# A change to a kernel

A Trainium2 kernel in raw Bass. Each change is traced through the code before it is run; then its result is given, and at the end why.

## The inputs

From the reference program:

~~~python
kernel_name = 'mk_decoder_postln_d1_seqx_r4_ef0be5'
~~~

The reference program's inputs, by name, type and shape:

~~~text
x: float32 [4, 512, 256]
ctx_768: float32 [4, 64, 192]
L0_attn_Wq: float32 [256, 256]
L0_attn_bq: float32 [256]
L0_attn_Wk: float32 [256, 256]
L0_attn_bk: float32 [256]
L0_attn_Wv: float32 [256, 256]
L0_attn_bv: float32 [256]
L0_attn_Wo: float32 [256, 256]
L0_attn_bo: float32 [256]
L0_xattn_w_q: float32 [256, 1024]
L0_xattn_w_k: float32 [192, 1024]
L0_xattn_w_v: float32 [192, 1024]
L0_xattn_w_out: float32 [1024, 256]
L0_xattn_b_out: float32 [256]
L0_ffn_Wg: float32 [8, 256]
L0_ffn_W1: float32 [8, 256, 1024]
L0_ffn_b1: float32 [8, 1024]
L0_ffn_W2: float32 [8, 1024, 256]
L0_ffn_b2: float32 [8, 256]
~~~

## The kernel

This version passes the check below. Parts that the changes do not touch are left out, as marked.

~~~python
import concourse.bass as bass
from concourse import mybir
from contextlib import ExitStack
F32 = mybir.dt.float32
F16 = mybir.dt.float16
I32 = mybir.dt.int32
U32 = mybir.dt.uint32
ALU = mybir.AluOpType
ACT = mybir.ActivationFunctionType
AX = mybir.AxisListType
NB, S, D = 4, 512, 256
T = NB * S
NQ = S // 128
NT = T // 128
DC = D // 128
H, HD = 16, 16
PAIRS = H // 2
GROUPS = H // 4
XH, XD, KV, DCOND = 16, 64, 64, 192
XA = XH * XD
NE, FF = 8, 1024
FM = FF // 128
SLOTS = 256
TILES = (2 * T + NE * (SLOTS - 1)) // SLOTS
HALVES = SLOTS // 128
EPS = 1e-5
WS = 64.0
XS = 16.0
QS = 4.0
# ... lines 30 to 41 left out
UNITS = GROUPS * NQ
# ... lines 43 to 45 left out
def prepare_steps():
    second = project_steps(1)
    steps = project_steps(0) + [("cT", 0), ("cT", 1), ("W", 0), ("W", 1)] + second[0:2]
# ... lines 49 to 51 left out
    first, last, m = 6, 6 + 16 + 6 + 30, 0
    for at, (kind, n, k) in enumerate(work):
# ... lines 54 to 60 left out
def alpha_steps():
    steps, n = [("s", 0), ("s", 1)], 0
    for u in range(UNITS):
# ... lines 64 to 78 left out
        if u == UNITS - 2:
            steps.append(("cx", 0))
        n = upto
    return steps + [("ct", GROUPS - 1), ("mT", 0), ("mT", 1)]
PREPARE = prepare_steps()
ALPHA = alpha_steps()
PROJECT, MAXIMA = ("xT", "q", "v"), ("m", "mT")
BETA = [("xT", 0), ("cx", 1), ("xT", 1), ("o", 0), ("o", 1), ("q", 0), ("q", 1), ("q", 2), ("q", 3), ("xa", 0),
# ... lines 87 to 95 stand in the diff
    with eng.Fori(0, LOOP) as i:
# ... lines 97 to 103 stand in the diff
    def __init__(self, steps, kinds, banks, full, empty, start):
        self.steps, self.kinds = steps, kinds
        self.banks, self.full, self.empty, self.start = banks, full, empty, start
    def uses(self, i):
        return [step for step in self.steps(i) if step[0] in self.kinds]
    def at(self, i, kind, n):
        use, k = self.uses(i).index((kind, n)), len(self.banks)
        if isinstance(i, int):
            use += sum(len(self.uses(None if j < LOOP else j)) for j in range(i))
            return use % k, use // k + self.start
        assert len(self.uses(i)) % k == 0
        return use % k, i * (len(self.uses(i)) // k) + use // k + self.start
# ... lines 116 to 120 left out
class Projection:
# ... lines 122 to 124 left out
        slot, value = self.g.at(i, "xT", n)
# ... lines 126 to 132 left out
    def pe_q(self, pe, i, n):
        if n % 4 == 0:
            for c in range(2):
                slot, value = self.g.at(i, "xT", n // 4 * 2 + c)
                pe.wait_ge(self.g.empty[slot], value + 1)
        slot, value = self.g.at(i, "q", n)
        pe.wait_ge(self.g.empty[slot], value)
        w, m, w_hl, xT = n % 4 // 2, n % 2, self.k["w_hl"], self.k["xT"]
        three(self.nc, self.g.banks[slot][:, :], lambda hl, c: w_hl[:, hl, w, c, m * 128:m * 128 + 128],
              lambda hl, c: xT[:, hl, c, :], DC).then_inc(self.g.full[slot], 1)
    def pe_v(self, pe, i, n):
        slot, value = self.g.at(i, "v", n)
        pe.wait_ge(self.g.empty[slot], value)
        w_hl, xT = self.k["w_hl"], self.k["xT"]
# ... lines 147 to 151 left out
    def act_x(self, act, i, n):
        slot, value = self.g.at(i, "xT", n)
        act.wait_ge(self.g.full[slot], value + 1)
        self.nc.scalar.activation(self.k["xT"][:, 0, n % 2, :], self.g.banks[slot][:, :], ACT.Copy,
                                  scale=XS).then_inc(self.s["hi_done"], 1)
    def act_q(self, act, i, n, before):
        qf = self.k["qf"]
        slot, value = self.g.at(i, "q", n)
        act.wait_ge(self.g.full[slot], value + 1)
        positive(act, self.s["qlo_done"], before + max(n - 1, 0))
        self.nc.scalar.activation(qf[:, n % 2, :], self.g.banks[slot][:, :], ACT.Identity,
                                  bias=self.k["qk_bias"][:, n % 4 // 2, n % 2:n % 2 + 1],
                                  scale=QS / (WS * XS) * (HD ** -0.5 if n % 4 < 2 else 1.0)
                                  ).then_inc(self.g.empty[slot], 1)
    def dve_x(self, dve, i, n):
        slot, _ = self.g.at(i, "xT", n)
        xT = self.k["xT"]
# ... lines 169 to 172 left out
        slot, value = self.g.at(i, "v", n)
# ... lines 174 to 180 left out
        slot, value = self.g.at(i, "q", n)
# ... lines 182 to 195 left out
        for hl in range(2):
# ... lines 197 to 199 left out
    def sp_stack(self, sp, b, qs, ks, done):
        rows = self.k["dram"]["qk"][bass.ds(b * 4 * D, 4 * D), :].rearrange(
            "(l t p r d) s -> l t r d p s", l=2, t=2, r=2, d=HD)
        for t, (dst, parts) in enumerate(((qs, (0, 0, 1)), (ks, (0, 1, 0)))):
            for par in range(2):
                for n, hl in enumerate(parts):
                    row = 64 * par + n * HD
                    sp.dma_start(dst[row:row + HD, :, :], rows[hl, t, par, :, :, :]).then_inc(done, 16)
def three(nc, out, left, right, n):
    for k in range(n):
        for m, (a, b) in enumerate(((0, 0), (0, 1), (1, 0))):
            last = nc.tensor.matmul(out, left(a, k), right(b, k), start=(k == 0 and m == 0),
                                    stop=(k == n - 1 and m == 2))
    return last
# ... lines 214 to 219 left out
        last = nc.tensor.matmul(bank[:, (n + 1) * wide - 128:(n + 1) * wide], k["ident16"][:, :], k["causal"][:, :],
                                start=False, stop=True)
# ... lines 222 to 227 left out
def prepare_block(nc, ctx, dram, keep):
    def sb(name, shape, dt=F32):
        return ctx.enter_context(nc.sbuf_tensor(name, shape, dt))
    def sem(name):
        return ctx.enter_context(nc.semaphore(name))
    ident, ident16, causal = keep["ident"], keep["ident16"], keep["causal"]
    w_hl, qk_bias, b_rows, power = keep["w_hl"], keep["qk_bias"], keep["b_rows"], keep["power"]
    w_f = sb("w_f", [128, 4, DC, D])
    wq_f = sb("wq_f", [128, DC, XA])
    wqT = sb("wqT", [128, 2, PAIRS, D], F16)
    wkv = sb("wkv", [128, 2, XA])
    wkv2 = sb("wkv2", [128, 2, XA])
    wout_f = sb("wout_f", [128, PAIRS, D])
# ... lines 241 to 246 stand in the diff
    stage = sb("stage", [128, 4, 2, 1024], F16)
    stage_f = w_f[:, :, :, :].rearrange("p w c n -> p (w c n)").rearrange("p (t n) -> p t n", t=2)
    R = [ctx.enter_context(nc.psum_tensor(f"prR{i}", [128, 2, 512], F32)) for i in range(2)]
    G = [ctx.enter_context(nc.psum_tensor(f"prG{i}", [128, 512], F32)) for i in range(4)]
    r = Slots(lambda _: PREPARE, R_KINDS, R, [sem(f"pr_full{i}") for i in range(2)], [sem(f"pr_empty{i}") for i in range(2)], 0)
    g = Slots(lambda _: PREPARE, G_KINDS, G, [sem(f"pg_full{i}") for i in range(4)], [sem(f"pg_empty{i}") for i in range(4)], 0)
    HIS = [step for step in PREPARE if step[0] in ("xT", "W", "kv", "A", "VW")]
# ... lines 254 to 258 left out
    wkv_in = [sem(f"wkv_in{i}") for i in range(2)]
    b_in, r_in, c_in, wq_in, wo_in = sem("b_in"), sem("r_in"), sem("c_in"), sem("wq_in"), sem("wo_in")
# ... lines 261 to 266 stand in the diff
    project = Projection(nc, keep, g, hi_count, s)
    PIECES = [step for step in PREPARE if step[0] in ("A", "VW")]
    def piece(row, par):
        return row.rearrange("p (b x r k) -> p r x b k", b=NB, r=2, x=2)[:, par, :, :, :]
    def diagonal(n, hl, par):
# ... lines 272 to 279 left out
    def _(sp):
# ... lines 281 to 283 left out
        def store(pieces):
            for kind, m in pieces:
# ... lines 286 to 288 left out
                else:
                    slot, value = r.at(0, kind, m)
                    sp.wait_ge(r.empty[slot], value + 1)
                if kind == "A":
# ... lines 293 to 295 left out
                    src = stage[:, n % 4, :, :].rearrange("p l (b n) -> p l b n", b=NB)
                else:
# ... lines 298 to 300 left out
                    src = stage[:, n % 4, :, :].rearrange("p l (h n) -> p l h n", h=1)
                for hl in range(2):
                    sp.dma_start(dst[:, hl, :, :], src[:, hl, :, :]).then_inc(staged[n % 4], 16)
# ... lines 304 to 312 left out
            sp.dma_start(wkv[:, n, :], dram[w][0:128, :]).then_inc(wkv_in[n], 16)
            sp.dma_start(wkv2[0:DCOND - 128, n, :], dram[w][128:DCOND, :]).then_inc(wkv_in[n], 16)
# ... lines 315 to 320 stand in the diff
        tokens(1, keep["x_tok"], s["x_in"])
        sp.wait_ge(s["qlo_done"], 4)
# ... lines 323 to 326 left out
        slot, value = g.at(0, "xT", 3)
# ... lines 328 to 333 left out
        before = PREPARE.index(("mT", 1))
        store([step for step in PIECES if PREPARE.index(step) < before])
        for n in range(2):
            slot, value = g.at(0, "mT", n)
            sp.wait_ge(g.empty[slot], value + 1)
# ... lines 339 to 344 left out
        store([step for step in PIECES if PREPARE.index(step) > before])
        sp.wait_ge(next_in, 12 * 16)
# ... lines 347 to 352 stand in the diff
    def _(pool):
        P = nc.gpsimd
        P.memset(ident[:, :], 0.0).then_inc(const_step, 1)
        P.memset(causal[:, :], 0.0).then_inc(const_step, 1)
        pool.wait_ge(const_step, 2)
        P.affine_select(out=ident[:, :], in_=ident[:, :], compare_op=ALU.not_equal, fill=1.0, base=0,
# ... lines 359 to 362 left out
        P.tensor_copy(ident16[:, :], ident[:, :]).then_inc(consts, 1)
# ... lines 364 to 373 left out
        for n in range(2):
            slot, value = g.at(0, "v", n)
            pool.wait_ge(g.empty[slot], value + 1)
# ... lines 377 to 379 left out
        for n in range(2 * NB):
            slot, value = r.at(0, "A", n)
            pool.wait_ge(r.empty[slot], value + 1)
            use = PIECES.index(("A", n))
            P.tensor_tensor(stage[:, use % 4, 1, :], stage_f[:, n % 2, :], stage[:, use % 4, 0, :],
                            ALU.subtract).then_inc(a_lo, 1)
    @block.scalar
    def _(act):
        A = nc.scalar
        def hi(out, bank, kind, n, scale):
            slot, value = r.at(0, kind, n)
            act.wait_ge(r.full[slot], value + 1)
            A.activation(out, bank(R[slot]), ACT.Copy, scale=scale).then_inc(hi_done, 1)
        for kind, n in PREPARE:
            if kind == "xT":
                project.act_x(act, 0, n)
                if n == 1:
                    for w in range(2):
                        act.wait_ge(w_in[w], 2 * 16)
                        A.activation(w_hl[:, 0, 2 * w:2 * w + 2, :, :].rearrange("p w c n -> p (w c n)"),
                                     w_f[:, 2 * w:2 * w + 2, :, :].rearrange("p w c n -> p (w c n)"), ACT.Copy,
                                     scale=WS).then_inc(w_hi, 1)
# ... lines 402 to 404 left out
            elif kind == "cT":
# ... lines 406 to 408 left out
                A.activation(cT[0:rows, n, :], G[slot][0:rows, 0:NB * KV], ACT.Copy).then_inc(g.empty[slot], 1)
            elif kind == "W":
                hi(wqT[:, 0, n * 4:n * 4 + 4, :].rearrange("p k n -> p (k n)"), lambda b: flat(b[:, :, :]), kind, n, WS)
            elif kind == "kv":
                slot, value = r.at(0, kind, n)
                act.wait_ge(diag_set, 4)
                act.wait_ge(r.full[slot], value + 1)
                for par in range(2):
# ... lines 417 to 422 stand in the diff
                                 scale=WS).then_inc(wout_hi, 1)
            elif kind in ("A", "VW"):
# ... lines 425 to 436 left out
                else:
                    A.activation(stage[:, use % 4, 0, :], flat(R[slot][:, :, :]), ACT.Copy,
                                 scale=1.0 / XS).then_inc(hi_done, 1)
            elif kind == "mT":
                slot, value = g.at(0, kind, n)
                act.wait_ge(g.full[slot], value + 1)
                A.activation(keep["neg_maxT"][:, n * 256:n * 256 + 256], G[slot][0:H, 0:256], ACT.Copy, scale=-1.0
                             ).then_inc(g.empty[slot], 1)
    @block.vector
    def _(dve):
        V = nc.vector
        V.memset(cT[DCOND - 128:, 1, :], 0.0).then_inc(pad_set, 1)
        V.memset(wkv2[DCOND - 128:, :, :], 0.0).then_inc(pad_set, 1)
        for hl in range(2):
            V.memset(v_diag[:, hl, :, :, :, :].rearrange("p k b r n -> p (k b r n)"), 0.0).then_inc(diag_set, 1)
        dve.wait_ge(b_in, 2 * 16)
        V.tensor_scalar(qk_bias[:, 0, :], qk_bias[:, 0, :], QS * HD ** -0.5, None, ALU.mult).then_inc(bias_done, 1)
        V.tensor_scalar(qk_bias[:, 1, :], qk_bias[:, 1, :], QS, None, ALU.mult).then_inc(bias_done, 1)
        def lo(out, bank, high, kind, n, scale):
            slot, _ = r.at(0, kind, n)
            dve.wait_ge(hi_done, hi_count(0, kind, n))
            V.scalar_tensor_tensor(out, bank(R[slot]), scale, high, ALU.mult, ALU.subtract).then_inc(r.empty[slot], 1)
        for kind, n in PREPARE:
            if kind == "xT":
                project.dve_x(dve, 0, n)
                if n == 1:
                    for w in range(2):
                        part = slice(2 * w, 2 * w + 2)
                        dve.wait_ge(w_hi, w + 1)
                        V.scalar_tensor_tensor(w_hl[:, 1, part, :, :].rearrange("p w c n -> p (w c n)"),
                                               w_f[:, part, :, :].rearrange("p w c n -> p (w c n)"), WS,
                                               w_hl[:, 0, part, :, :].rearrange("p w c n -> p (w c n)"),
                                               ALU.mult, ALU.subtract).then_inc(w_lo, 1)
            elif kind == "q":
                project.dve_q(dve, 0, n, n // 4 * 32)
                if n == 1:
                    for hl in range(2):
                        V.memset(k_diag[:, hl, :, :, :].rearrange("p k r n -> p (k r n)"), 0.0).then_inc(diag_set, 1)
# ... lines 475 to 478 left out
            elif kind == "W":
                lo(wqT[:, 1, n * 4:n * 4 + 4, :].rearrange("p k n -> p (k n)"), lambda b: flat(b[:, :, :]),
                   wqT[:, 0, n * 4:n * 4 + 4, :].rearrange("p k n -> p (k n)"), kind, n, WS)
            elif kind == "kv":
                slot, _ = r.at(0, kind, n)
                dve.wait_ge(hi_done, hi_count(0, kind, n))
                for par in range(2):
                    rows, out = diagonal(n, 1, par)
# ... lines 487 to 492 stand in the diff
                                           wout[:, 0, :, :].rearrange("p k n -> p (k n)"),
                                           ALU.mult, ALU.subtract).then_inc(wout_lo, 1)
            elif kind == "VW":
                use = PIECES.index((kind, n))
                lo(stage[:, use % 4, 1, :], lambda b: flat(b[:, :, :]), stage[:, use % 4, 0, :], kind, n, 1.0 / XS)
            elif kind == "m":
                slot, value = g.at(0, kind, n)
                dve.wait_ge(g.full[slot], value + 1)
                reduce_maxima(nc, keep, G[slot], MAXES[n]).then_inc(g.empty[slot], 1)
    @block.tensor
    def _(pe):
        M = nc.tensor
        def opened(slots, kind, n):
            slot, value = slots.at(0, kind, n)
            positive(pe, slots.empty[slot], value)
            return slots.banks[slot], slots.full[slot]
        def read(slots, kind, n):
            slot, value = slots.at(0, kind, n)
            pe.wait_ge(slots.empty[slot], value + 1)
        pe.wait_ge(consts, 1)
        for kind, n in PREPARE:
# ... lines 514 to 598 left out
def attention_block(nc, ctx, dram, keep):
    START = 1
    def sb(name, shape, dt=F32):
        return ctx.enter_context(nc.sbuf_tensor(name, shape, dt))
    def sem(name):
        return ctx.enter_context(nc.semaphore(name))
    ident, w_hl, b_rows, power = keep["ident"], keep["w_hl"], keep["b_rows"], keep["power"]
    x2_all, x_res, v_aug = keep["x2_all"], keep["x_res"], keep["v_aug"]
# ... lines 607 to 628 left out
    G = [ctx.enter_context(nc.psum_tensor(f"G{i}", [128, 512], F32)) for i in range(2)]
# ... lines 630 to 650 left out
    xb_done, x1b_done, x1_ready, x2_ready = sem("xb_done"), sem("x1b_done"), sem("x1_ready"), sem("x2_ready")
# ... lines 652 to 705 left out
        for done, count in ((x_in, LOOP * 16 + START), (xr_in, (NB - 1) * 16 + START),
                            (stack_m, LOOP * 12 * 16 + START), (stack_e, (NB - 1) * 14 * 16 + START),
                            (ax_in, NB * 16), (vw_in, NB * 16)):
# ... lines 709 to 752 left out
    def _(act):
        A = nc.scalar
# ... lines 755 to 758 left out
        def trip(i):
# ... lines 760 to 762 left out
            for n in range(SCORES):
# ... lines 764 to 768 left out
                A.activation(probs[:, n % 4, :, 0:S - 128 * j], R[slot][:, :, 0:S - 128 * j], ACT.Exp,
                             scale=1.0 / (QS * QS)).then_inc(r.empty[slot], 1)
# ... lines 771 to 774 left out
            if later(i, 1):
                act.wait_ge(m_stored, i * 16 + START)
                for n in range(2):
                    slot, value = g.at(i, "mT", n)
                    act.wait_ge(g.full[slot], value + 1)
                    A.activation(keep["neg_maxT"][:, n * 256:n * 256 + 256], G[slot][0:H, 0:256], ACT.Copy,
                                 scale=-1.0).then_inc(g.empty[slot], 1)
# ... lines 782 to 790 left out
            def x_exp(t):
                slot, value = r.at(i, "S", t)
                act.wait_ge(r.empty[slot], value + 1)
                A.activation(e_x[:, t, :], e_x[:, t, :], ACT.Exp,
                             scale=XD ** -0.5 / (WS * XS)).then_inc(e_exp, 1)
# ... lines 796 to 808 left out
    def _(dve):
        V = nc.vector
        STEPS_DVE = GROUPS + 4 + 2 * NQ
        def trip(i):
            count = [0]
            def after(ins):
                count[0] += 1
                ins.then_inc(dve_step, 1)
                dve.wait_ge(dve_step, i * STEPS_DVE + count[0])
            def lo(kind, n, out, slots, bank, high, scale):
                slot, _ = slots.at(i, kind, n)
                dve.wait_ge(hi_done, hi_count(i, kind, n))
                V.scalar_tensor_tensor(out, bank(slots.banks[slot]), scale, high, ALU.mult, ALU.subtract
                                       ).then_inc(slots.empty[slot], 1)
            def normalize(gr):
# ... lines 824 to 827 left out
                V.tensor_tensor(ctx_tok[:, :, gr * 64:gr * 64 + 64].rearrange("p t (h d) -> p t h d", h=4),
                                bank[:, :, :, 0:HD], inv[:, gr, :, :].unsqueeze(3).to_broadcast([128, NQ, 4, HD]),
                                ALU.mult).then_inc(g.empty[slot], 1)
# ... lines 831 to 847 left out
            for kind, n in trip_steps(i):
                if kind == "m":
                    slot, value = g.at(i, kind, n)
                    dve.wait_ge(g.full[slot], value + 1)
                    reduce_maxima(nc, keep, G[slot], MAXES[n]).then_inc(g.empty[slot], 1)
                elif kind == "ct":
                    normalize(n)
                elif kind == "cx":
# ... lines 856 to 861 stand in the diff
                dve.wait_ge(g.full[slot], value + 1)
                V.scalar_tensor_tensor(x1[:, 2 * n:2 * n + 2, :],
                                       G[slot][:, :].rearrange("p (t d) -> p t d", t=2), 1.0 / (WS * XS),
                                       x_res[:, 2 * n:2 * n + 2, :], ALU.mult, ALU.add).then_inc(g.empty[slot], 1)
                dve.wait_ge(g.empty[slot], value + 1)
# ... lines 867 to 874 left out
            def x_shift(t):
# ... lines 876 to 879 left out
                V.tensor_tensor(e_x[:, t, :].rearrange("p (h k) -> p h k", h=XH), s3,
                                xmax[:, t, :].unsqueeze(2).to_broadcast([128, XH, KV]),
                                ALU.subtract).then_inc(r.empty[slot], 1)
# ... lines 883 to 887 left out
            def p_lo(t):
                high = pT[:, t % 2, 0, :, :].rearrange("p k q -> p (k q)")
                slots, kind = turned(t)
                lo(kind, t, pT[:, t % 2, 1, :, :].rearrange("p k q -> p (k q)"), slots, lambda b: flat(b[:, :, :]), high, WS)
            def x_out(t):
                slot, value = g.at(i, "O", t)
                dve.wait_ge(g.full[slot], value + 1)
                V.scalar_tensor_tensor(x2[:, t, :], G[slot][:, 0:D], 1.0 / (WS * WS), x1_b[:, t, :],
                                       ALU.mult, ALU.add).then_inc(g.empty[slot], 1)
                if t % 2 == 1:
                    dve.wait_ge(g.empty[slot], value + 1)
# ... lines 899 to 912 left out
            dve.wait_ge(x2_ready, i * 2 + START)
# ... lines 914 to 919 left out
            scaled(2, x2_all, x2, x2_ready)
            x_out(2)
# ... lines 922 to 928 stand in the diff
        M = nc.tensor
        def trip(i):
            def opened(slots, kind, n):
                slot, value = slots.at(i, kind, n)
                pe.wait_ge(slots.empty[slot], value)
                return slots.banks[slot], slots.full[slot]
            def read(slots, kind, n):
                slot, value = slots.at(i, kind, n)
                pe.wait_ge(slots.empty[slot], value + 1)
# ... lines 938 to 951 left out
            def weigh(u):
                gr, j = u // NQ, u % NQ
                if j == 0:
                    pe.wait_ge(pv_empty[gr % 2], i * 2 + gr // 2 + START)
# ... lines 956 to 961 left out
            def tokens(gr):
                pe.wait_ge(pv_empty[gr % 2], i * 2 + gr // 2 + 1 + START)
# ... lines 964 to 967 left out
            pe.wait_ge(v_copied, i + START)
            pe.wait_ge(stack_e, i * 14 * 16 + START)
            if later(i, 1):
                pe.wait_ge(stack_m, i * 12 * 16 + START)
            for kind, n in trip_steps(i):
# ... lines 973 to 985 left out
                elif kind == "mT":
                    if n == 0:
                        read(g, "m", len(MAXES) - 2)
                        read(g, "m", len(MAXES) - 1)
                    bank, full = opened(g, kind, n)
                    for t in range(2):
                        last = M.transpose(bank[0:H, t * 128:t * 128 + 128], keep["rowmax"][:, 2 * n + t, :],
                                           ident[:, :])
# ... lines 994 to 999 stand in the diff
                    project.pe_v(pe, i, n)
                elif kind == "o":
                    if n == 0:
                        for c in range(DC):
                            read(g, "cx", c)
                    bank, full = opened(g, kind, n)
# ... lines 1006 to 1030 left out
                elif kind == "O":
# ... lines 1032 to 1036 left out
                    three(nc, bank[:, 0:D], lambda hl, k: pT[:, n % 2, hl, k, :],
                          lambda hl, k: vw[:, hl, k, :], PAIRS).then_inc(full, 1)
        run_trips(nc.tensor, trip)
def expert_block(nc, ctx, dram, keep):
    ident, ident16, z = keep["ident"], keep["ident16"], keep["x2_all"]
    def sb(name, shape, dt=F32):
        return ctx.enter_context(nc.sbuf_tensor(name, shape, dt))
    def sem(name):
        return ctx.enter_context(nc.semaphore(name))
    before = sb("before", [128, 128], F16)
    ones16 = sb("ones16", [128, 128], F16)
    iota_e = sb("iota_e", [128, NE])
# ... lines 1049 to 1061 stand in the diff
    run = sb("run", [128, 2, NT, NE])
    fits = sb("fits", [128, NE, NE])
    tiles_e = sb("tiles_e", [128, NE])
# ... lines 1065 to 1068 left out
    slot = sb("slot", [128, 2, NT], I32)
# ... lines 1070 to 1080 left out
    src_f = sb("src_f", [128, (TILES + 1) * HALVES])
    dst_f = sb("dst_f", [128, TILES * HALVES])
    spare_f = sb("spare_f", [128, TILES * HALVES])
    src = sb("src", [128, 2, HALVES], I32)
# ... lines 1085 to 1096 left out
    xT = sb("xT2", [128, 2, 2 * DC, SLOTS], F16)
# ... lines 1098 to 1106 left out
    meanvar = sb("meanvar2", [128, 2, NQ, 2])
    rstd = sb("rstd2", [128, 2, NQ])
    HB = [ctx.enter_context(nc.psum_tensor(f"HB{i}", [128, 2, SLOTS], F32)) for i in range(4)]
# ... lines 1110 to 1117 stand in the diff
    gather_seen, scatter_seen = sem("gather_seen"), sem("scatter_seen")
    x_stored, placed, mapped, src_done, dst_done = (
        sem("x_stored"), sem("placed"), sem("mapped"), sem("src_done"), sem("dst_done"))
# ... lines 1121 to 1124 left out
    w1_hi, w2_hi, w1_split, w2_split = sem("w1_hi"), sem("w2_hi"), sem("w1_split"), sem("w2_split")
    xt_full, xt_hi, xt_done, b1_done = sem("xt_full"), sem("xt_hi"), sem("xt_done"), sem("b1_done")
# ... lines 1127 to 1133 stand in the diff
    part_done, part_added = sem("part_done"), sem("part_added")
    var_done, pool_step, rstd_done = sem("var2_done"), sem("pool2_step"), sem("rstd2_done")
    z_done, stored = sem("z_done"), sem("stored")
    TRIPS = (TILES - 3) // 2
    assert TILES % 2 == 1 and NT // NQ * NQ == NT and T // SLOTS <= NE
    def run_steps(eng, step):
        step(0, 0, 0)
        step(1, 0, 1)
        with eng.Fori(0, TRIPS) as i:
            step(2 * i + 2, i + 1, 0)
            step(2 * i + 3, i + 1, 1)
        step(TILES - 1, TILES // 2, 0)
    def is_int(n, *values):
        return isinstance(n, int) and n in values
    def following(n, j, q):
        return n + 1, j + q, 1 - q
# ... lines 1150 to 1156 stand in the diff
        for k in range(NT // NQ):
            sp.dma_start(dram["xs"][k * S:(k + 1) * S, :].rearrange("(t p) d -> p t d", p=128),
# ... lines 1159 to 1172 left out
        sp.wait_ge(y_out[0], (TILES + 1) // 2 * HALVES * 16)
        sp.wait_ge(y_out[1], TILES // 2 * HALVES * 16)
# ... lines 1175 to 1184 left out
    def _(pool):
# ... lines 1186 to 1189 left out
        P.iota(eid[:, :], pattern=[[1, TILES]], base=0, channel_multiplier=0).then_inc(const_step, 1)
# ... lines 1191 to 1195 left out
        P.iota(own_i[:, :], pattern=[[128, TILES * HALVES]], base=0, channel_multiplier=1).then_inc(const_step, 1)
# ... lines 1197 to 1223 left out
        def step(n, j, q):
# ... lines 1225 to 1236 left out
        def root(k):
# ... lines 1238 to 1242 left out
            P.tensor_tensor(shift[:, k % 2, :], rstd[:, k % 2, :], meanvar[:, k % 2, :, 0], ALU.mult).then_inc(pool_step, 1)
            pool.wait_ge(pool_step, 3 * k + 3)
            P.tensor_tensor(shift[:, k % 2, :], shift[:, k % 2, :], power[:, 2 * NQ:], ALU.mult).then_inc(rstd_done, 1)
        for k in range(1, NT // NQ):
            add_part(k)
            root(k - 1)
        root(NT // NQ - 1)
# ... lines 1250 to 1264 stand in the diff
        def w1_high(n, j, q):
            act.wait_ge(w1_in[q], j * 16 + 16)
            if not is_int(n, 0, 1):
                act.wait_ge(h_full, 4 * n - 4)
            A.activation(w1[:, q, 0, :, :].rearrange("p c f -> p (c f)"),
                         w1f[:, q, :, :].rearrange("p c f -> p (c f)"), ACT.Copy, scale=WS).then_inc(w1_hi, 1)
        def step(n, j, q):
# ... lines 1272 to 1287 left out
            A.activation(w2[:, q, 0, :, :].rearrange("p m d -> p (m d)"),
                         w2f[:, q, :, :].rearrange("p m d -> p (m d)"), ACT.Copy, scale=WS).then_inc(w2_hi, 1)
# ... lines 1290 to 1297 left out
        def normalize(k):
            act.wait_ge(rstd_done, k + 1)
            for t in range(k * NQ, (k + 1) * NQ):
                last = A.activation(z[:, t, :], z[:, t, :], ACT.Identity, bias=shift[:, k % 2, t % NQ:t % NQ + 1],
                                    scale=rstd[:, k % 2, t % NQ:t % NQ + 1])
# ... lines 1303 to 1308 left out
    def _(dve):
        V = nc.vector
        count = [0]
        def after(ins):
            count[0] += 1
            ins.then_inc(rt_step, 1)
            dve.wait_ge(rt_step, count[0])
# ... lines 1316 to 1330 stand in the diff
        after(last)
        V.tensor_tensor(gap[:, :], top[:, :, 1], top[:, :, 0], ALU.subtract).then_inc(gap_done, 1)
        for t in range(NT):
            last = V.max_index(topi[:, t, :], top[:, t, :], logits[:, t * NE:t * NE + NE])
        after(last)
        after(V.tensor_copy(topf[:, :, :], topi[:, :, 0:2]))
# ... lines 1337 to 1354 left out
        at = 0
# ... lines 1356 to 1379 left out
        for c in range(2):
            ct = slice(c * NT, c * NT + NT)
            last = V.tensor_tensor(in_half[:, 0, ct, :], in_half[:, 1, ct, :],
                                   wide(token_f[:, 0, :].unsqueeze(2), NT, TILES * HALVES), ALU.mult)
        after(last)
        V.tensor_scalar(in_half[:, 1, 0:NT, :], in_half[:, 1, 0:NT, :], 2.0, None, ALU.mult).then_inc(placed, 1)
        for c in range(2):
# ... lines 1387 to 1399 stand in the diff
        V.scalar_tensor_tensor(dst_f[:, :], dst_f[:, :], 2.0 * T, spare_f[:, :], ALU.add, ALU.add).then_inc(slot_done, 1)
        dve.wait_ge(slot_done, 1)
        dve.wait_ge(eid_done, 1)
        def ready(n, j, q):
            e = nc.vector.value_load(eid[0:1, bass.ds(n, 1)], min_val=0, max_val=NE - 1)
            V.tensor_copy(b1[:, q, :], b1T[:, bass.ds(e * FM, FM)]).then_inc(b1_done, 1)
            dve.wait_ge(xt_hi, n + 1)
            V.scalar_tensor_tensor(xT[:, q, DC:, :], XB[:, :, :], XS, xT[:, q, 0:DC, :],
                                   ALU.mult, ALU.subtract).then_inc(xt_done, 1)
            V.tensor_copy(src[:, 1 - q, :], src_f[:, bass.ds(n * HALVES + HALVES, HALVES)]).then_inc(src_done, 1)
        def w1_low(n, q):
            dve.wait_ge(w1_hi, n + 1)
            V.scalar_tensor_tensor(w1[:, q, 1, :, :].rearrange("p c f -> p (c f)"),
                                   w1f[:, q, :, :].rearrange("p c f -> p (c f)"), WS,
                                   w1[:, q, 0, :, :].rearrange("p c f -> p (c f)"),
                                   ALU.mult, ALU.subtract).then_inc(w1_split, 1)
        def output(n, j, q):
            e = nc.vector.value_load(eid[0:1, bass.ds(n, 1)], min_val=0, max_val=NE - 1)
            V.tensor_copy(b2[:, q, :], b2_rows[:, bass.ds(e * D, D)]).then_inc(b2_done, 1)
            if not is_int(n, 0, 1):
                dve.wait_ge(y_out[q], j * HALVES * 16)
            V.tensor_copy(dst[:, q, :], dst_f[:, bass.ds(n * HALVES, HALVES)]).then_inc(dst_done, 1)
            dve.wait_ge(b2_done, n + 1)
            dve.wait_ge(y_full, n + 1)
            V.scalar_tensor_tensor(y[:, q, :, :], YB[q][:, :, :], 1.0 / (WS * XS),
                                   wide(b2[:, q, :].unsqueeze(1), 2, D), ALU.mult, ALU.add).then_inc(y_done, 1)
        def step(n, j, q):
# ... lines 1427 to 1430 left out
            for b in range(4):
                pair = slice(2 * b, 2 * b + 2)
                dve.wait_ge(h_gelu, 4 * n + b + 1)
                V.tensor_scalar(h[:, q, 0, pair, :], hf[:, pair, :], XS, None, ALU.mult).then_inc(h_hi, 1)
                dve.wait_ge(h_hi, 4 * n + b + 1)
                V.scalar_tensor_tensor(h[:, q, 1, pair, :], hf[:, pair, :], XS, h[:, q, 0, pair, :],
                                       ALU.mult, ALU.subtract).then_inc(h_split, 1)
# ... lines 1438 to 1440 left out
            V.scalar_tensor_tensor(w2[:, q, 1, :, :].rearrange("p m d -> p (m d)"),
                                   w2f[:, q, :, :].rearrange("p m d -> p (m d)"), WS,
                                   w2[:, q, 0, :, :].rearrange("p m d -> p (m d)"),
                                   ALU.mult, ALU.subtract).then_inc(w2_split, 1)
# ... lines 1445 to 1474 left out
    def _(pe):
        M = nc.tensor
        def router(n):
            pe.wait_ge(lt_lo, n + 1)
            for t in range(2):
                at = (2 * n + t) * NE
# ... lines 1481 to 1497 stand in the diff
        pe.wait_ge(hot_done, 1)
        hot2 = hot16[:, :, :].rearrange("p t e -> p (t e)")
        M.matmul(rank, before[:, :], hot2, start=True, stop=True)
        M.matmul(total, ones16[:, :], hot2, start=True, stop=True).then_inc(ranks, 1)
        for i in range(2 * NT):
            pe.wait_ge(placed, i + 2)
            last = M.matmul(slot_map, in_row[:, i, :], in_half[:, :, i, :], start=i == 0, stop=i == 2 * NT - 1)
        last.then_inc(mapped, 1)
        def transposes(n, j, q):
            pe.wait_ge(xg_in[q], (j + 1) * HALVES * 16)
# ... lines 1508 to 1523 left out
        def step(n, j, q):
# ... lines 1525 to 1539 left out
        run_steps(nc.tensor, step)
        second(TILES - 1, TILES // 2, 0)
def decoder_layer(nc, dram):
    def buffers(ctx, keep, *names):
        for name, shape, dt in names:
# ... lines 1545 to 1551 stand in the diff
                    ("x_tok", [128, NQ, D], F32), ("x_res", [128, NQ, D], F32),
                    ("xT", [128, 2, DC, S], F16),
                    ("qf", [128, 2, S], F32),
                    ("qk", [128, 2, 4, S], F16),
                    ("qs_m", [128, PAIRS, S], F16), ("ks_m", [128, PAIRS, S], F16),
                    ("qs_e", [128, PAIRS, S], F16), ("ks_e", [128, PAIRS, S], F16),
# ... lines 1558 to 1577 left out
    arrays, dram = {}, {}
# ... lines 1579 to 1582 left out
        elif short in ("bq", "bk"):
# ... lines 1584 to 1588 left out
        dram[short] = nc.dram_tensor("in_" + short, a.shape, mybir.dt.from_np(a.dtype), kind="ExternalInput").ap()
# ... lines 1590 to 1593 left out
        dram[name] = nc.dram_tensor("scratch_" + name, shape, dt).ap()
# ... lines 1595 to 1597 left out
~~~

## The check

Each version is built for the chip and then run in the instruction-level simulator with its race detector on. The run must end, and the outputs must be finite and agree with the reference within bounds. A version can fail by a data race, a semaphore race, a deadlock, NaN or inf, wrong values, a read of memory that it has not written, or a refusal by the build. The simulator fills memory that was never written with NaN and refuses most reads of bytes that still belong to an earlier tile.

## Change 1, to the kernel above

~~~diff
--- before.py
+++ after.py
@@ -87,9 +87,19 @@
         ("xa", 1), ("v", 0), ("S", 0), ("S", 1), ("v", 1), ("S", 2), ("Tp", 0), ("S", 3), ("T", 1), ("O", 0), ("O", 1),
         ("Tp", 2), ("T", 3), ("O", 2), ("O", 3)]
 LOOP = NB - 2
+EARLY = (NB - 1) * NQ // 2
+assert 2 * EARLY < UNITS
 def trip_steps(i):
-    skipped = () if not isinstance(i, int) else PROJECT if i < NB - 1 else PROJECT + MAXIMA
-    return [step for step in ALPHA + BETA if step[0] not in skipped]
+    if later(i, 1):
+        skipped = PROJECT if isinstance(i, int) else ()
+        return [step for step in ALPHA + BETA if step[0] not in skipped]
+    steps = []
+    for step in ALPHA + BETA:
+        if step[0] not in PROJECT + MAXIMA:
+            steps.append(step)
+        if step[0] == "w" and 1 <= step[1] <= 2 * EARLY:
+            steps.append(("rt" if step[1] % 2 else "lg", (step[1] - 1) // 2))
+    return steps
 def later(i, n):
     return not isinstance(i, int) or i + n < NB
 def run_trips(eng, trip):
@@ -97,7 +107,7 @@
         trip(i)
     for i in range(LOOP, NB):
         trip(i)
-G_KINDS = ("xT", "q", "v", "cT", "m", "mT", "ct", "cx", "o", "xa", "O")
+G_KINDS = ("xT", "q", "v", "cT", "m", "mT", "ct", "cx", "o", "xa", "O", "rt", "lg")
 R_KINDS = ("W", "kv", "A", "VW", "s", "S", "T")
 P_KINDS = ("Tp",)
 class Slots:
@@ -241,6 +251,7 @@
     wout = sb("wout", [128, 2, PAIRS, D], F16)
     KT = NB * KV // 128
     cond = sb("cond", [128, KT, DCOND])
+    wg, wg_f = keep["wg"], sb("wg_f", [128, DC, NE])
     cT = sb("cT", [128, 2, NB * KV])
     k_diag = sb("k_diag", [128, 2, PAIRS, 2, NB * KV], F16)
     v_diag = sb("v_diag", [128, 2, PAIRS, NB, 2, KV], F16)
@@ -261,6 +272,7 @@
     const_step, consts = sem("const_step"), sem("consts")
     w_hi, w_lo, wout_hi, wout_lo = sem("w_hi"), sem("w_lo"), sem("wout_hi"), sem("wout_lo")
     stack_set, pad_set, diag_set, a_lo = sem("stack_set"), sem("pad_set"), sem("diag_set"), sem("a_lo")
+    wg_in, wg_hi, wg_lo = sem("wg_in"), sem("wg_hi"), sem("wg_lo")
     bias_done, stack_in, next_in = sem("bias_done"), sem("stack_in"), sem("next_in")
     m_stored, m_in, xr_in = sem("pm_stored"), sem("pm_in"), sem("pxr_in")
     staged = [sem(f"staged{i}") for i in range(4)]
@@ -315,6 +327,7 @@
         for n, b in enumerate(("bo", "bv", "b_out")):
             sp.dma_start(b_rows[:, n, :], dram[b].partition_broadcast(128)).then_inc(r_in, 16)
         sp.dma_start(wout_f[:, :, :], dram["w_out"].rearrange("(k p) n -> p k n", p=128)).then_inc(wo_in, 16)
+        sp.dma_start(wg_f[:, :, :], dram["WgT"]).then_inc(wg_in, 16)
         tokens(0, keep["x_res"], xr_in)
         slot, value = g.at(0, "xT", 1)
         sp.wait_ge(g.full[slot], value + 1)
@@ -347,6 +360,7 @@
         sp.wait_ge(m_in, 32)
         for n in range(4):
             sp.wait_ge(staged[n], len(PIECES) // 4 * 32)
+        sp.wait_ge(wg_lo, 1)
         sp.wait_ge(s["x_in"], 48)
         sp.wait_ge(xr_in, 16)
     @block.gpsimd
@@ -417,6 +431,9 @@
                     rows, out = diagonal(n, 0, par)
                     last = A.activation(out, diagonal_in(n, slot, rows), ACT.Copy, scale=XS)
                 last.then_inc(hi_done, 1)
+                if n == 3:
+                    act.wait_ge(wg_in, 16)
+                    A.activation(wg[:, 0, :, :], wg_f[:, :, :], ACT.Copy, scale=WS).then_inc(wg_hi, 1)
                 if n == 1:
                     act.wait_ge(wo_in, 16)
                     A.activation(wout[:, 0, :, :].rearrange("p k n -> p (k n)"), flat(wout_f[:, :, :]), ACT.Copy,
@@ -487,6 +504,10 @@
                     last = V.scalar_tensor_tensor(out, diagonal_in(n, slot, rows), XS, diagonal(n, 0, par)[1],
                                                   ALU.mult, ALU.subtract)
                 last.then_inc(r.empty[slot], 1)
+                if n == 3:
+                    dve.wait_ge(wg_hi, 1)
+                    V.scalar_tensor_tensor(wg[:, 1, :, :], wg_f[:, :, :], WS, wg[:, 0, :, :], ALU.mult,
+                                           ALU.subtract).then_inc(wg_lo, 1)
                 if n == 1:
                     dve.wait_ge(wout_hi, 1)
                     V.scalar_tensor_tensor(wout[:, 1, :, :].rearrange("p k n -> p (k n)"), flat(wout_f[:, :, :]), WS,
@@ -856,6 +877,18 @@
                     lo("cx", n, ctxT[:, 1, n, :], g, lambda b: b[:, :], ctxT[:, 0, n, :], XS)
                 elif kind == "xT":
                     project.dve_x(dve, i, n)
+                elif kind == "rt":
+                    slot, value = g.at(i, kind, n)
+                    dve.wait_ge(g.full[slot], value + 1)
+                    high, low = (keep["xT"][:, hl, :, n % 2 * 256:n % 2 * 256 + 256] for hl in range(2))
+                    bank = G[slot][:, :].rearrange("p (c q) -> p c q", c=DC)
+                    after(V.tensor_scalar(high, bank, XS, None, ALU.mult))
+                    V.scalar_tensor_tensor(low, bank, XS, high, ALU.mult, ALU.subtract).then_inc(g.empty[slot], 1)
+                elif kind == "lg":
+                    slot, value = g.at(i, kind, n)
+                    dve.wait_ge(g.full[slot], value + 1)
+                    V.tensor_scalar(keep["logits"][:, n * 2 * NE:(n + 1) * 2 * NE], G[slot][:, 0:2 * NE],
+                                    1.0 / (WS * XS), None, ALU.mult).then_inc(g.empty[slot], 1)
             dve.wait_ge(xb_done, i + 1)
             for n in range(2):
                 slot, value = g.at(i, "o", n)
@@ -922,7 +955,7 @@
             x_out(3)
             moments(3, x2)
             scaled(3, x2_all, x2, x2_ready)
-            assert count[0] == STEPS_DVE, count
+            assert count[0] == STEPS_DVE + (0 if later(i, 1) else EARLY), count
         run_trips(nc.vector, trip)
     @block.tensor
     def _(pe):
@@ -994,6 +1027,25 @@
                     last.then_inc(full, 1)
                 elif kind == "xT":
                     project.pe_x(pe, i, n, i * 16 + START)
+                elif kind == "rt":
+                    if n == 0:
+                        pe.wait_ge(x2_ready, (NB - 1) * 2 + START)
+                    bank, full = opened(g, kind, n)
+                    for c in range(DC):
+                        for t in range(2):
+                            at = (2 * c + t) * 128
+                            last = M.transpose(bank[:, at:at + 128], x2_all[:, 2 * n + t, c * 128:c * 128 + 128],
+                                               ident[:, :])
+                    last.then_inc(full, 1)
+                elif kind == "lg":
+                    read(g, "rt", n)
+                    bank, full = opened(g, kind, n)
+                    for t in range(2):
+                        at = n % 2 * 256 + t * 128
+                        last = three(nc, bank[:, t * NE:t * NE + NE],
+                                     lambda hl, c: keep["xT"][:, hl, c, at:at + 128],
+                                     lambda hl, c: keep["wg"][:, hl, c, :], DC)
+                    last.then_inc(full, 1)
                 elif kind == "q":
                     project.pe_q(pe, i, n)
                 elif kind == "v":
@@ -1049,13 +1101,12 @@
     iota_s = sb("iota_s", [128, NE])
     iota_t = sb("iota_t", [128, TILES])
     iota_h = sb("iota_h", [128, TILES * HALVES])
-    wg_f = sb("wg_f", [128, DC, NE])
-    wg = sb("wg", [128, 2, DC, NE], F16)
-    logits = sb("logits", [128, NT * NE])
+    wg, logits = keep["wg"], keep["logits"]
     top = sb("top", [128, NT, 8])
     topi = sb("topi", [128, NT, 8], U32)
     topf = sb("topf", [128, NT, 2])
     gap = sb("gap", [128, NT])
+    table = sb("table", [128, 1])
     gate = sb("gate", [128, 2, NT])
     hot = sb("hot", [128, 2, NT, NE])
     hot16 = sb("hot16", [128, NT, NE], F16)
@@ -1110,8 +1161,9 @@
     YB = [ctx.enter_context(nc.psum_tensor(f"YB{i}", [128, 2, D], F32)) for i in range(2)]
     XBS = [ctx.enter_context(nc.psum_tensor(f"XB{i}", [128, DC, SLOTS], F32)) for i in range(2)]
     XB = XBS[0]
+    LATE = NT // 2 - EARLY
     slot_map = YB[0][:, :, 0:TILES * HALVES]
-    LB, rank, total, b1B = HB[2][:, 0, 0:NT * NE], HB[3][:, 0, 0:128], HB[3][:, 0, 128:256], HB[3][:, 1, 0:NE * FM]
+    LB, rank, total, b1B = HB[2][:, 0, 0:LATE * 2 * NE], HB[3][:, 0, 0:128], HB[3][:, 0, 128:256], HB[3][:, 1, 0:NE * FM]
     const_step, consts, rt_step, ranks = sem("ec_step"), sem("ec_done"), sem("rt_step"), sem("ranks")
     gap_done, gexp_done, slot_done, eid_done, b1_in = (
         sem("gap_done"), sem("gexp_done"), sem("slot_done"), sem("eid_done"), sem("b1_in"))
@@ -1127,7 +1179,6 @@
     h_full, h_gelu, h_hi, h_split = sem("h_full"), sem("h_gelu"), sem("h_hi"), sem("h_split")
     y_full, y_done = sem("y_full"), sem("y_done")
     y_out = [sem(f"y_out{i}") for i in range(2)]
-    wg_in, wg_hi, wg_lo = sem("wg_in"), sem("wg_hi"), sem("wg_lo")
     lt_full, lt_hi, lt_lo, lg_done = sem("lt_full"), sem("lt_hi"), sem("lt_lo"), sem("lg_done")
     hot_done = sem("hot_done")
     parts_in = [sem(f"parts_in{i}") for i in range(NT // NQ)]
@@ -1150,7 +1201,6 @@
     block = ctx.enter_context(nc.Block())
     @block.sync
     def _(sp):
-        sp.dma_start(wg_f[:, :, :], dram["WgT"]).then_inc(wg_in, 16)
         sp.dma_start(b1r[:, :], dram["b1"].rearrange("e (m p) -> (e m) p", p=128)).then_inc(b1_in, 16)
         sp.dma_start(b2_rows[:, :], dram["b2"].rearrange("e d -> (e d)")
                      .partition_broadcast(128)).then_inc(b2_in, 16)
@@ -1250,15 +1300,14 @@
     @block.scalar
     def _(act):
         A = nc.scalar
-        act.wait_ge(wg_in, 16)
-        A.activation(wg[:, 0, :, :], wg_f[:, :, :], ACT.Copy, scale=WS).then_inc(wg_hi, 1)
-        for n in range(NT // 2):
+        for n in range(LATE):
             act.wait_ge(lt_full, n + 1)
             if n >= 2:
                 act.wait_ge(lg_done, n - 1)
             A.activation(xT[:, n % 2, 0:DC, :], XBS[n % 2][:, :, :], ACT.Copy, scale=XS).then_inc(lt_hi, 1)
         act.wait_ge(gap_done, 1)
         A.activation(gate[:, 1, :], gap[:, :], ACT.Exp).then_inc(gexp_done, 1)
+        A.activation(table[:, :], gap[:, 0:1], ACT.Gelu)
         def x_high(n, q):
             act.wait_ge(xt_full, n + 1)
             A.activation(xT[:, q, 0:DC, :], XB[:, :, :], ACT.Copy, scale=XS).then_inc(xt_hi, 1)
@@ -1316,15 +1365,12 @@
         def wide(ap, *shape):
             return ap.to_broadcast([128, *shape])
         V.memset(src_f[:, TILES * HALVES:], 0.0)
-        dve.wait_ge(wg_hi, 1)
-        V.scalar_tensor_tensor(wg[:, 1, :, :], wg_f[:, :, :], WS, wg[:, 0, :, :], ALU.mult,
-                               ALU.subtract).then_inc(wg_lo, 1)
-        for n in range(NT // 2):
+        for n in range(LATE):
             dve.wait_ge(lt_hi, n + 1)
             V.scalar_tensor_tensor(xT[:, n % 2, DC:, :], XBS[n % 2][:, :, :], XS, xT[:, n % 2, 0:DC, :],
                                    ALU.mult, ALU.subtract).then_inc(lt_lo, 1)
-        dve.wait_ge(lg_done, NT // 2)
-        after(V.tensor_scalar(logits[:, :], LB, 1.0 / (WS * XS), None, ALU.mult))
+        dve.wait_ge(lg_done, LATE)
+        after(V.tensor_scalar(logits[:, EARLY * 2 * NE:], LB, 1.0 / (WS * XS), None, ALU.mult))
         dve.wait_ge(consts, 7)
         for t in range(NT):
             last = V.max(top[:, t, :], logits[:, t * NE:t * NE + NE])
@@ -1387,13 +1433,13 @@
             for t in range(NT):
                 V.tensor_scalar(in_row[:, c * NT + t, :], iota_r[:, :], row_f[:, c, t:t + 1], None,
                                 ALU.is_equal).then_inc(placed, 1)
+        dve.wait_ge(mapped, 1)
+        after(V.tensor_copy(src_f[:, 0:TILES * HALVES], slot_map[:, 0, :]))
+        V.tensor_copy(src[:, 0, :], src_f[:, 0:HALVES]).then_inc(src_done, 1)
         dve.wait_ge(gexp_done, 1)
         after(V.tensor_scalar(gap[:, :], gate[:, 1, :], 1.0, None, ALU.add))
         after(V.reciprocal(gate[:, 0, :], gap[:, :]))
         after(V.tensor_tensor(gate[:, 1, :], gate[:, 1, :], gate[:, 0, :], ALU.mult))
-        dve.wait_ge(mapped, 1)
-        after(V.tensor_copy(src_f[:, 0:TILES * HALVES], slot_map[:, 0, :]))
-        V.tensor_copy(src[:, 0, :], src_f[:, 0:HALVES]).then_inc(src_done, 1)
         after(V.scalar_tensor_tensor(dst_f[:, :], slot_map[:, 1, :], -float(T), src_f[:, 0:TILES * HALVES],
                                      ALU.mult, ALU.add))
         after(V.scalar_tensor_tensor(spare_f[:, :], slot_map[:, 1, :], 0.0, own_f[:, :], ALU.is_equal, ALU.mult))
@@ -1481,17 +1527,15 @@
                 last = three(nc, LB[:, at:at + NE], lambda hl, c: xT[:, n % 2, hl * DC + c, t * 128:t * 128 + 128],
                              lambda hl, c: wg[:, hl, c, :], DC)
             last.then_inc(lg_done, 1)
-        for n in range(NT // 2):
+        for n in range(LATE):
             for c in range(DC):
                 for t in range(2):
                     last = M.transpose(XBS[n % 2][:, c, t * 128:t * 128 + 128],
-                                       z[:, 2 * n + t, c * 128:c * 128 + 128], ident[:, :])
+                                       z[:, 2 * (EARLY + n) + t, c * 128:c * 128 + 128], ident[:, :])
             last.then_inc(lt_full, 1)
-            if n == 0:
-                pe.wait_ge(wg_lo, 1)
-            else:
+            if n > 0:
                 router(n - 1)
-        router(NT // 2 - 1)
+        router(LATE - 1)
         pe.wait_ge(consts, 7)
         pe.wait_ge(b1_in, 16)
         M.transpose(b1B, b1r[:, :], ident[0:NE * FM, 0:NE * FM])
@@ -1545,7 +1589,8 @@
             keep[name] = ctx.enter_context(nc.sbuf_tensor(name, shape, dt))
     with ExitStack() as outer:
         keep = {"dram": dram}
-        buffers(outer, keep, ("ident", [128, 128], F32), ("ident16", [128, 128], F16), ("x2_all", [128, NT, D], F32))
+        buffers(outer, keep, ("ident", [128, 128], F32), ("ident16", [128, 128], F16), ("x2_all", [128, NT, D], F32),
+                ("wg", [128, 2, DC, NE], F16), ("logits", [128, NT * NE], F32))
         with ExitStack() as attention:
             buffers(attention, keep,
                     ("causal", [128, 128], F16), ("power", [128, 2 * NQ], F32),
~~~

### Trace

1. The hunks, in order:
   - `EARLY` = 3·4//2 = 6. The last trip's list gains `rt`/`lg` n = 0..5 after "w" 1..12, and `G_KINDS` grows.
   - Prepare gains `wg_f`, `wg_in/wg_hi/wg_lo`, the WgT DMA, an SP wait, and an ACT and a DVE op at "kv" 3.
   - Attention DVE gains `rt` (PSUM to `keep["xT"]`) and `lg` (PSUM to `keep["logits"]`); the step assertion grows by 6.
   - Attention PE gains transposes of `x2_all` and router matmuls on G banks.
   - Expert: `wg` and `logits` come from `keep`; `table` [128,1] is new; `LATE` = 8−6 = 2; `LB` shrinks to 32 columns; the wg semaphores, DMA and split leave.
   - Expert ACT: a new Gelu into `table`, reading `gap[:, 0:1]`.
   - Expert DVE: the `gexp_done` group moves below the `mapped` group.
   - Expert PE: transposes use tiles 2·(6+n); the `wg_lo` wait goes.
   - Outer buffers gain `wg` (64 B) and `logits` (512 B).

2. Step lists. For trips in the loop and i = 2, `later(i, 1)` holds, so the lists equal the old ones: all steps in the loop, minus PROJECT at 2. At i = 3 the list omits PROJECT and MAXIMA, and adds rt0 after w1, lg0 after w2, up to rt5 after w11 and lg5 after w12. `Slots.at` sums the earlier trips' uses, which did not change, and takes `index` in the new list. All users of G call the same method, so banks and values shift together. The generator of "w" steps is left out; the names match the code's use of `weigh(u)`.

3. Prepare. Does "kv" 3 exist? K gives 8 chunks × 256 columns = 2048, two R tiles of 1024; V gives 8 chunks × 256, two more. So n runs 0..3. ACT waits `wg_in` 16, writes `wg[:, 0]` and increments `wg_hi`; DVE waits for 1 and writes `wg[:, 1]`. SP issues the DMA beside that of `wout_f`, which "kv" 1 already needs. SP's `wait_ge(wg_lo, 1)` is met by that DVE op. No cycle appears, and the pre-existing increments of `hi_done` and `r.empty` still sit on their own instructions.

4. Is `x2_all` ready when PE transposes it? PE waits `x2_ready` for 3·2+1 = 7. The printed base `dve.wait_ge(x2_ready, i * 2 + START)` gives two increments a trip, so 7 means trips 0..2 are done, tiles 0..11. rt5 reads tiles 10 and 11. The body of `scaled` is left out. Trip 3 writes tiles 12..15, which are disjoint.

5. `keep["xT"]` reused as scratch: can an older reader still be at it? Projection runs only in loop trips; its PE reads precede the rt transposes on PE. The Trainium skill's TensorE page says MATMULs start and complete in program order, so `g.full` of rt0 implies those reads are over. For rt2, which rewrites half 0, lg0 stands earlier on PE than rt2, and DVE waits for rt2's `full`. That closes the reuse.

6. `rt` on DVE: bank view [128, 2, 256], high [128, 2, 256]. `after` waits on `dve_step` before the subtraction reads `high`. Base i·STEPS_DVE with i = 3 is unaffected by six more counts in the final trip, and the assertion adds 6. Each vector op has a single PSUM tensor input, as the hardware requires.

7. `lg` on PE: `read(g, "rt", n)` waits for the DVE subtraction, which follows `high`. Columns t·8..t·8+8 receive complete groups one after the other, so the second `start` disturbs no open group. The `at` in the lambda is used inside `three` at once. DVE evacuates 16 columns per n into `logits` 0..95. PE reopens a bank only after its `empty` count. DVE and PE meet rt, lg and ct in one common order, and rt needs only the data of trips 0..2, so no deadlock shows.

8. Expert router: n = 0, 1 on `XBS[0]`, `XBS[1]`; `lg_done` reaches 2 and DVE waits for 2. `logits[:, 96:]` has 32 columns, equal to `LB`. Tiles 12..15 are transposed. `wg` was written two blocks earlier, so the removed `wg_hi`/`wg_lo` waits guard nothing here. ACT's `n >= 2` branch simply never runs.

9. Moved DVE group: `src_f` is written, `after` waits, then `src[:, 0, :]` is copied. `dst_f` reads `src_f` and `slot_map` later, still after `mapped`. The gate arithmetic still waits `gexp_done` 1. This ordering holds for the values.

10. The new Gelu.
    `A.activation(gate[:, 1, :], gap[:, :], ACT.Exp).then_inc(gexp_done, 1)`
    `A.activation(table[:, :], gap[:, 0:1], ACT.Gelu)`
    Its operand `gap` was written by DVE before `gap_done`, so that read has data. `table` is never read. Who next writes `gap`? DVE: `dve.wait_ge(gexp_done, 1)` then `after(V.tensor_scalar(gap[:, :], gate[:, 1, :], 1.0, None, ALU.add))`. The increment belongs to the Exp, which precedes the Gelu. Does another wait cover the Gelu? It carries no increment. DVE's waits before that write are `mapped` from PE, its own steps and `gexp_done`.

11. Could a transitive path close it? Later ACT work such as `x_high` waits `xt_full`, and its increment `xt_hi` reaches DVE only in `ready`, after the gate arithmetic. `mapped` comes from PE, whose inputs there are `placed`, `hot_done` and in_row/in_half, produced by DVE. None of the printed waits comes from ACT after the Gelu. So ACT's read of `gap[:, 0:1]` and DVE's write of `gap` share 4 bytes per partition with no order between them. The overview of the Trainium skill says engines run in parallel and synchronise only through semaphores. The move below `mapped` gives distance in time, yet no edge.

12. Space: 576 to about 640 B more per partition in prepare and attention; the totals cannot be formed.

13. Weighing: the router moved into attention is ordered throughout on the printed lines. The unordered pair on `gap` stands on every schedule, since no semaphore that DVE waits for before that write follows the Gelu, even though in time the Gelu would usually be over. The values would stay right, as `table` is unused. The forecast is that the race detector reports ACT's Gelu read of `gap` against the DVE write; the remaining doubt is whether distance in time hides it from the detector.

Verdict before the run: it fails with a data race (chance of passing: 19 in 100).

### Result

The version failed with a data race.

~~~text
RaceCondition: Single-core race (core 0)
WRITE(gap) without proper synchronization with prior op READ(gap) which is Activation instruction #284, but this WRITE is only synchronized with Activation instructions through #283.
Prior Instruction I-5627 : ACT Activation out=[dt.float32@table_set:[[1, 128], [1, 1]]] in=[dt.float32@gap_set:[[16, 128], [1, 1]], 0, 1, 0] func=ActivationFunctionType.Gelu 
Current Instruction I-5999 : DVE TensorScalarPtr wait:S[gexp_done]>=1 out=[dt.float32@gap_set:[[16, 128], [1, 16]]] in=[dt.float32@gate_set+16:[[32, 128], [1, 16]], 1] op0=AluOpType.add reverse0=False op1=AluOpType.bypass reverse1=False apply_transpose=False is_tensor_scalar_addr=False is_scalar_tensor_tensor=False is_tensor_tensor_scan=False negate_second_output=False  update:S[rt_step]++1
~~~

## Trying a fix

Steps 10 and 11 found this fault. Activation #284 (I-5627) is the Gelu reading `gap[:, 0:1]`, and #283 is the Exp behind `gexp_done`>=1. DVE write I-5999 must also wait for the Gelu: a second increment and count 2 keep both moves.

~~~diff
--- before.py
+++ after.py
@@ -1308,5 +1308,5 @@
         act.wait_ge(gap_done, 1)
         A.activation(gate[:, 1, :], gap[:, :], ACT.Exp).then_inc(gexp_done, 1)
-        A.activation(table[:, :], gap[:, 0:1], ACT.Gelu)
+        A.activation(table[:, :], gap[:, 0:1], ACT.Gelu).then_inc(gexp_done, 1)
         def x_high(n, q):
             act.wait_ge(xt_full, n + 1)
@@ -1437,5 +1437,5 @@
         after(V.tensor_copy(src_f[:, 0:TILES * HALVES], slot_map[:, 0, :]))
         V.tensor_copy(src[:, 0, :], src_f[:, 0:HALVES]).then_inc(src_done, 1)
-        dve.wait_ge(gexp_done, 1)
+        dve.wait_ge(gexp_done, 2)
         after(V.tensor_scalar(gap[:, :], gate[:, 1, :], 1.0, None, ALU.add))
         after(V.reciprocal(gate[:, 0, :], gap[:, :]))
~~~

The count 2 is reached only when both Exp and Gelu have completed, so the read of `gap` and the write of `gate` precede the DVE group. The Gelu waits on nothing from that group, so no deadlock arises, and no buffer grows. The remaining risks are another use of `gexp_done` in a left-out line, and a second fault hidden by the first in the moved router code or the later expert steps. Chance of passing: 88 in 100.

The patched version passed the check.

The run confirms that waiting for the Gelu's own increment removes the race; the patched version was not run on a chip. The patch cures the fault and keeps every hunk. It gives up the overlap of DVE's gate arithmetic with the Gelu. Issuing the Gelu before the Exp, with `gexp_done` left on the Exp at count 1, is likely another place to mend; it would leave the Exp, not the Gelu, as the last of the two functions on ACT, and it was not tried.

## Why change 1 failed

Deciding rule, shown by the message: a write needs an ordering edge from every earlier reader on another engine, and an increment on one instruction says nothing of the next one. In the kernel before the change the Exp was the last printed ACT reader of `gap`, so its increment of `gexp_done` sufficed.

On a chip the outputs would not suffer, by the code: `table` is a new name that no printed line reads, and a late read cannot alter what DVE writes (not run).

The trace in hindsight. Steps 10 and 11 decided it, and both hold: step 10 on the pair of accesses, step 11 on the missing path from ACT.

Step 5's "Projection runs only in loop trips" is true inside the attention block alone, since the prepare block also calls `project.act_x` and `project.dve_x`.

Step 3 rested on a guess about what "kv" 3 covers, and step 4 on the left-out body of `scaled` for which tiles each trip fills. Step 11 spoke of printed waits only; the message confirms that no unseen wait covers the Gelu. The patched version keeps the prepare split, the router in attention, the moved gate arithmetic and the smaller expert router. Its pass speaks for steps 3 to 9 and for the space left open in step 12, though no run tested any of these hunks alone.

To carry over. When an instruction is added after the one that carries a semaphore increment, list what it reads and writes, and check that each later conflicting access on another engine is ordered after it, by its own increment or by a path through a later one, even if its result is thrown away.
